# A change to a kernel

A Trainium2 kernel in raw Bass. Each change is traced through the code before it is run; then its result is given, and at the end why.

## The inputs

The reference program's inputs, by name, type and shape:

~~~text
x: float32 [8, 128, 512]
ctx_4096: float32 [8, 128, 512]
L0_attn_w_in: float32 [1284, 512]
L0_attn_conv_w: float32 [768, 4]
L0_attn_conv_b: float32 [768]
L0_attn_A_log: float32 [4]
L0_attn_D: float32 [4]
L0_attn_dt_bias: float32 [4]
L0_attn_w_out: float32 [512, 512]
L0_attn_ln1_w: float32 [512]
L0_attn_ln2_w: float32 [512]
L0_attn_gate_w: float32 [1792, 512]
L0_attn_up_w: float32 [1792, 512]
L0_attn_down_w: float32 [512, 1792]
L0_ffn_W_up: float32 [512, 512]
L0_ffn_gate_w: float32 [4, 512]
L0_ffn_expert_bias: float32 [4]
L0_ffn_lora_A: float32 [4, 8, 512]
L0_ffn_lora_B: float32 [4, 512, 8]
~~~

## The kernel

This version passes the check below. Parts that the changes do not touch are left out, as marked.

~~~python
from contextlib import ExitStack
import concourse.bass as bass
from concourse import mybir
F32 = mybir.dt.float32
F32R = mybir.dt.float32r
BF16 = mybir.dt.bfloat16
ALU = mybir.AluOpType
ACT = mybir.ActivationFunctionType
AX = mybir.AxisListType
LN_EXP = "natural_log_exp_and_others"
P = 128
D = 512
DC = D // P
B = 8
L = 128
TOK = B * L
HALF = TOK // 2
HB = B // 2
H = 4
INTER = 1792
NM = INTER // P
E = 4
RANK = 8
EPS = 1e-5
FUTURE = 1e30
CH = 1024
N_IN = 11
N_CONV = 6
IN_CHUNKS = (N_IN + 1) // 2
OUT_CHUNK = IN_CHUNKS
GU_CHUNK = OUT_CHUNK + 2
LOOP_CHUNK = GU_CHUNK + 2
N_CHUNKS = LOOP_CHUNK + 3 * (NM // 2)
RAW = 3
SEGS = ((0, 8), (8, 10), (10, 12), (12, 14))
END_SEGS = ((0, 7), (7, 8), (8, 9), (9, 10), (10, 14))
IN_ORDER = ((0, 0), (1, 0), (0, 1), (1, 1)) + tuple((m, hf) for m in range(2, N_IN) for hf in range(2))
N_CONST = 11
def raw_slot(n):
    return (n - LOOP_CHUNK) % RAW
def build(nc, x, ctx, ctxT, wstream, conv_w, conv_b, a_log, d_skip, dt_bias, ln1_w, ln2_w,
          gate_lora, expert_bias, lora_b, out):
    es = ExitStack()
    with es:
        def sb(name, shape, dt=F32):
            return es.enter_context(nc.sbuf_tensor(name, shape, dt))
        def sem(name):
            return es.enter_context(nc.semaphore(name))
        cols_t = sb("cols", [P, 2 * 2 * DC * HALF], F32R)
        cols = cols_t[:, :].rearrange("p (b s n) -> p b s n", b=2, s=2)
# ... lines 51 to 115 left out
        bank = [es.enter_context(nc.psum_tensor(f"bank{i}", [P, D], F32)) for i in range(8)]
# ... lines 117 to 127 left out
        w_hi = sem("w_hi")
        w_lo = sem("w_lo")
        ring_lo = sem("ring_lo")
        sq1, lr1, rs1, hn1 = sem("sq1"), sem("lr1"), sem("rs1"), sem("hn1")
# ... lines 132 to 140 left out
        sq2, lr2, rs2, hn2 = sem("sq2"), sem("lr2"), sem("rs2"), sem("hn2")
        h2_ps, h2_hi, h2_lo = sem("h2_ps"), sem("h2_hi"), sem("h2_lo")
        gu_done, sg_ok, hid_ok = sem("gu_done"), sem("sg_ok"), sem("hid_ok")
        lb_ok = sem("lb_ok")
        hid_hi, hid_lo, down_ps = sem("hid_hi"), sem("hid_lo"), sem("down_ps")
        ln_u, ln_st, ln_mv, ln_log, ln_rs, ln_out = (
            [sem(f"ln{i}_{what}") for i in (1, 2, 3)] for what in ("u", "st", "mv", "log", "rs", "out"))
        q_ps, q_ok, sc_ps, mx_ok, ex_ok = sem("q_ps"), sem("q_ok"), sem("sc_ps"), sem("mx_ok"), sem("ex_ok")
        rinv_ok, exT_ps, exT_ok, pv_ps = sem("rinv_ok"), sem("exT_ps"), sem("exT_ok"), sem("pv_ps")
        x2_ps, x2_ok, x2_hi, x2_lo = sem("x2_ps"), sem("x2_ok"), sem("x2_hi"), sem("x2_lo")
        route_ps, lg_step, z_step, zm_ok = sem("route_ps"), sem("lg_step"), sem("z_step"), sem("zm_ok")
        zmT_ps, zmT_ok, ffn_ps = sem("zmT_ps"), sem("zmT_ok"), sem("ffn_ps")
        block = es.enter_context(nc.Block())
        def tok(b):
            return bass.ts(b, L)
        def token_cols(t, part):
            return colsT[:, t // HB, part, :, bass.ts(t % HB, P)]
        def half(hf):
            return bass.ts(hf, HALF)
        def blocks(ap):
            return ap.rearrange("p (c q) -> p c q", c=DC)
        def context(t):
            return (big[:, bass.ds(t * (NM * P), D)], big[:, bass.ds(t * (NM * P) + D, D)])
        @block.sync
        def _(sp):
            def load_chunk(n):
                sp.dma_start(raw[:, raw_slot(n), :], wstream[n]).then_inc(raw_in[raw_slot(n)], 16)
            for t in range(2):
                sp.dma_start(rows[:, t, :], x[t]).then_inc(x_in[t], 16)
            sp.dma_start(ln1r, ln1_w.partition_broadcast(P)).then_inc(ln1_in, 16)
            for t in range(2, HB):
                sp.dma_start(rows[:, t, :], x[t]).then_inc(x_in[t], 16)
            load_chunk(0)
            for dst, src in ((alog[:, :], a_log), (dtb[:, :], dt_bias), (cw[:, :, :], conv_w),
                             (cb[:, :], conv_b), (dsk[:, :], d_skip.partition_broadcast(P)),
                             (ln2r, ln2_w.partition_broadcast(P)), (ga[:, :, :], gate_lora),
                             *((lb[bass.ts(i, E * RANK), :], lora_b) for i in range(3)), (eb[:, :], expert_bias.partition_broadcast(P))):
                sp.dma_start(dst, src).then_inc(const_in, 16)
            for t in range(HB, B):
                sp.dma_start(rows[:, t, :], x[t]).then_inc(x_in[t], 16)
            load_chunk(1)
            load_chunk(2)
            for n in range(RAW, LOOP_CHUNK):
                sp.wait_ge(w_lo, n - RAW + 1)
                load_chunk(n)
            for i in range(RAW):
                sp.wait_ge(w_lo, LOOP_CHUNK + i - RAW + 1)
                load_chunk(LOOP_CHUNK + i)
            with sp.Fori(1, NM // 2) as j:
                chunks = [sp.snap(3 * j + (LOOP_CHUNK + i)) for i in range(RAW)]
                for i in range(RAW):
                    if i == 0:
                        sp.wait_ge(w_lo, j + LOOP_CHUNK)
                    else:
                        sp.wait_ge(ring_lo, 2 * j + (i - 2))
                    sp.dma_start(raw[:, i, :], wstream[bass.ds(chunks[i], 1)]
                                 .rearrange("a p n -> (a p) n")).then_inc(raw_in[i], 16)
            for t in range(B):
                sp.wait_ge(hid_lo, t + 1)
                if t >= 2:
                    sp.wait_ge(ctx_in[t % 2], 32 * (t // 2))
                keyT, key = context(t)
                sp.dma_start(keyT, ctxT[t]).then_inc(ctx_in[t % 2], 16)
                sp.dma_start(key, ctx[t]).then_inc(ctx_in[t % 2], 16)
            sp.wait_ge(stored, 16 * B)
        @block.gpsimd
        def _(pool):
            pool.memset(ident[:, :], 0.0).then_inc(pool_setup, 1)
            pool.memset(sel, 1.0).then_inc(pool_setup, 1)
            pool.wait_ge(pool_setup, 2)
            pool.affine_select(out=ident[:, :], in_=ident[:, :], compare_op=ALU.not_equal, fill=1.0,
                               base=0, pattern=[[-1, P]], channel_multiplier=1).then_inc(pool_setup, 1)
            pool.affine_select(out=sel, in_=sel, compare_op=ALU.is_equal, fill=0.0,
                               base=0, pattern=[[-1, H], [0, P]], channel_multiplier=1).then_inc(pool_setup, 1)
            pool.memset(future, 0.0).then_inc(pool_setup, 1)
            pool.wait_ge(pool_setup, 5)
            pool.tensor_copy(identb[:, :], ident[:, :]).then_inc(pool_setup, 1)
            pool.affine_select(out=future, in_=future, compare_op=ALU.is_ge, fill=FUTURE, base=0,
                               pattern=[[0, H], [1, L]], channel_multiplier=-1).then_inc(pool_setup, 1)
            for e in range(E):
                mm = pool.memset(codes[:, e:e + 1], float(E - e))
            mm.then_inc(pool_setup, 1)
            def lo_part(n, dst, hi):
                pool.wait_ge(w_hi, n + 1)
                pool.tensor_tensor(dst, raw[:, raw_slot(n), :], hi.bitcast(F32), ALU.subtract).then_inc(w_lo, 1)
            for n in range(IN_CHUNKS):
                lo_part(n, ringS[:, n % 2, 1, :], ringS[:, n % 2, 0, :])
                if n == 0:
                    pool.wait_ge(const_in, 16 * N_CONST)
                    pool.tensor_copy(lbS[:, :], lb[:, :]).then_inc(lb_ok, 1)
                    pool.wait_ge(lb_ok, 1)
                    third = slice(2 * E * RANK, 3 * E * RANK)
                    pool.tensor_tensor(lbS[third, :], lb[third, :], lbS[third, :].bitcast(F32), ALU.subtract) \
                        .then_inc(lb_ok, 1)
                    pool.wait_ge(lb_ok, 2)
            def skip(b):
                d = dec[:, b % 2, :, :]
                if b == 0:
                    pool.wait_ge(vec_setup, 2)
                pool.wait_ge(att_ok, H * (b + 1))
                pool.tensor_tensor(d, d, dI, ALU.add).then_inc(attd_ok, 1)
            def residual(b):
                pool.wait_ge(h_ok, b + 1)
                pool.tensor_tensor(rows[:, b, :], rows[:, b, :], acc[:, b % 2, :], ALU.add).then_inc(hx_ok, 1)
            skip(0)
            skip(1)
            for i in range(2):
                lo_part(OUT_CHUNK + i, wdS[:, 1, bass.ts(i, CH)], wdS[:, 0, bass.ts(i, CH)])
            for b in range(B + 1):
                if b + 2 < B:
                    skip(b + 2)
                if b >= 1:
                    residual(b - 1)
                if b == 4:
                    for i in range(2):
                        lo_part(GU_CHUNK + i, ringS[:, i, 1, :], ringS[:, i, 0, :])
            pool.memset(zm, 0.0).then_inc(zm_clear, 1)
            with pool.Fori(0, NM // 2) as j:
                pool.wait_ge(w_hi, 3 * j + (LOOP_CHUNK + 1))
                pool.tensor_tensor(wdS_t[:, bass.ds(j * CH + NM * D, CH)], raw[:, 0, :],
                                   wdS_t[:, bass.ds(j * CH, CH)].bitcast(F32), ALU.subtract).then_inc(w_lo, 1)
        N_DVE_IP = 2 + 2 * N_CONV
        IN_BANK = [2 + n % 6 if n <= N_DVE_IP else (7, 2, 3, 4)[(n - N_DVE_IP - 1) % 4] for n in range(2 * N_IN)]
        def conv_product(i):
            return IN_ORDER.index((1 + i // 2, i % 2))
        def three_pass(pe, ps, a_hi, a_lo, b_hi, b_lo, first, last):
            pe.matmul(ps, a_hi, b_lo, start=first, stop=False)
            pe.matmul(ps, a_hi, b_hi, start=False, stop=False)
            return pe.matmul(ps, a_lo, b_hi, start=False, stop=last)
        @block.tensor
        def _(pe):
            def turn_h(t):
                pe.wait_ge(hn1, t + 1)
                if t >= 2:
                    pe.wait_ge(hT_lo, t - 1)
                for c in range(DC):
                    mm = pe.transpose(bank[t % 2][:, bass.ts(c, P)], hn[:, t % 2, bass.ts(c, P)], ident[:, :])
                mm.then_inc(hT_ps, 1)
            def in_proj(n, parts=1, part=0):
                m, hf = IN_ORDER[n]
                width = HALF // parts
                pe.wait_ge(w_lo, m // 2 + 1)
                pe.wait_ge(hT_lo, HB * hf + (part + 1) * HB // parts)
                for before in range(n - 1, -1, -1):
                    if IN_BANK[before] == IN_BANK[n]:
                        if before < N_DVE_IP:
                            pe.wait_ge(ip_used, before + 1)
                        else:
                            pe.wait_ge(z_done, before - N_DVE_IP + 1)
                        break
                w = ringS[:, (m // 2) % 2, :, bass.ts(m % 2, D)]
                q = bass.ts(part, width)
                for c in range(DC):
                    mm = three_pass(pe, bank[IN_BANK[n]][:, bass.ts(part, width)], w[:, 0, bass.ts(c, P)],
                                    w[:, 1, bass.ts(c, P)], colsT[:, hf, 0, c, q], colsT[:, hf, 1, c, q],
                                    c == 0, c == DC - 1)
                if part == parts - 1:
                    mm.then_inc(ip_done, 1)
            def scores_of(b):
                pe.wait_ge(cs_ok, b + 1)
                if b >= 2:
                    pe.wait_ge(dec_exp, H * (b - 1))
                pe.matmul(bank[b % 2][:, :], identb[:, :], future, start=True, stop=False)
                for h in range(H):
                    pe.matmul(bank[b % 2][:, bass.ts(h, L)], sel[:, h, :], negcs[:, tok(b)],
                              start=False, stop=(h == H - 1))
                pe.wait_ge(cv_done, 2 * N_CONV - 1 + b // HB)
                if b == 0:
                    pe.wait_ge(ip_used, N_DVE_IP)
                else:
                    pe.wait_ge(xb_ok, b)
                pe.transpose(bank[5][:, 0:P], xT[:, tok(b)], ident[:, :])
                pe.transpose(bank[5][:, P:P + H], negcs[:, tok(b)], ident[0:H, 0:H])
                pe.transpose(bank[5][:, P + H:P + 2 * H], dt_row[:, tok(b)], ident[0:H, 0:H])
                if b >= 1:
                    pe.wait_ge(att_ok, H * b)
                pe.matmul(bank[6][:, :], bT[:, tok(b)], cT[:, :, tok(b)], start=True, stop=True).then_inc(s1_done, 1)
            def y_of(b):
                pe.wait_ge(attd_ok, b + 1)
                pe.wait_ge(xb_ok, b + 1)
                if b >= 1:
                    pe.wait_ge(y_gated, b)
                else:
                    pe.wait_ge(z_done, 6)
                pe.matmul(bank[7][:, :], xb[:, b % 2, 0:P], dec[:, b % 2, :, :], start=True, stop=True) \
                    .then_inc(y_ps, 1)
            def out_proj(b):
                if b == 0:
                    pe.wait_ge(w_lo, OUT_CHUNK + 2)
                    pe.wait_ge(z_done, 2 * H)
                pe.wait_ge(y_lo, b + 1)
                if b >= 2:
                    pe.wait_ge(h_ok, b - 1)
                for c in range(DC):
                    mm = three_pass(pe, bank[2 + b % 2][:, :], token_cols(b, 0)[:, c, :], token_cols(b, 1)[:, c, :],
                                    wdS[:, 0, bass.ts(c, D)], wdS[:, 1, bass.ts(c, D)], c == 0, c == DC - 1)
                mm.then_inc(op_done, 1)
            def turn_h2(b, bk):
                pe.wait_ge(hn2, b + 1)
                if b >= 1:
                    pe.wait_ge(h2_lo, b if bk == 4 else B - 2)
                for c in range(DC):
                    mm = pe.transpose(bank[bk][:, bass.ts(c, P)], acc[:, b % 2, bass.ts(c, P)], ident[:, :])
                mm.then_inc(h2_ps, 1)
            def gate_up(par, hf):
                for g in range(2):
                    for c in range(DC):
                        col = g * D + c * P
                        mm = three_pass(pe, bank[4 * par + 2 * hf + g][:, :],
                                        ringS[:, par, 0, col:col + P], ringS[:, par, 1, col:col + P],
                                        colsT[:, hf, 0, c, :], colsT[:, hf, 1, c, :], c == 0, c == DC - 1)
                mm.then_inc(gu_done, 1)
            def keep_warm(count, bk, weights, values):
                for _ in range(count):
                    pe.matmul(bank[bk][:, :], weights, values, start=True, stop=True)
            zeros = (7, idle[:, 0, 0:P], idle)
            WARM = (4, 4, 2, 2, 2)
            pe.wait_ge(idle_ok, 1)
            keep_warm(12, *zeros)
            pe.wait_ge(pool_setup, 8)
            turn_h(0)
            turn_h(1)
            keep_warm(WARM[0], *zeros)
            turn_h(2)
            keep_warm(WARM[1], *zeros)
            in_proj(0, 2, 0)
            turn_h(3)
            in_proj(1, 2, 0)
            keep_warm(WARM[2], *zeros)
            in_proj(0, 2, 1)
            turn_h(4)
            in_proj(1, 2, 1)
            turn_h(5)
            keep_warm(WARM[3], *zeros)
            turn_h(6)
            in_proj(2, 2, 0)
            turn_h(7)
            in_proj(3, 2, 0)
            keep_warm(WARM[4], *zeros)
            in_proj(2, 2, 1)
            in_proj(3, 2, 1)
            scores_after = {N_DVE_IP + 2: 0, N_DVE_IP + 4: 1, N_DVE_IP + 7: 2}
            for n in range(4, 2 * N_IN):
                in_proj(n)
                if n in scores_after:
                    scores_of(scores_after[n])
            for b in range(B + 1):
                if b < B:
                    y_of(b)
                if 3 <= b < B - 2:
                    scores_of(b + 2)
                if b >= 3:
                    turn_h2(b - 3, 4)
                if b >= 1:
                    out_proj(b - 1)
                if 1 <= b < 3:
                    scores_of(b + 2)
            pe.wait_ge(w_lo, LOOP_CHUNK)
            pe.wait_ge(h2_lo, B - 2)
            gate_up(0, 0)
            turn_h2(B - 2, 6)
            turn_h2(B - 1, 7)
            gate_up(1, 0)
            pe.wait_ge(h2_lo, B)
            gate_up(0, 1)
            gate_up(1, 1)
            with pe.Fori(1, NM // 2) as j:
                for hf in range(2):
                    for par in range(2):
                        if hf == 0:
                            pe.wait_ge(ring_lo, 2 * j + (par - 1))
                        pe.wait_ge(hid_ok, 4 * j + (2 * hf + par - 3))
                        gate_up(par, hf)
            def down(t, par, seg, first_use, segs=SEGS):
                k0, k1 = segs[seg]
                if k0 == 0:
                    pe.wait_ge(hid_lo, t + 1)
                    if not first_use:
                        pe.wait_ge(ln_u[0], t - 1)
                for k in range(k0, k1):
                    mm = three_pass(pe, bank[par][:, :], hidS[:, par, 0, bass.ts(k, P)],
                                    hidS[:, par, 1, bass.ts(k, P)], wdS[:, 0, bass.ts(k, D)],
                                    wdS[:, 1, bass.ts(k, D)], k == 0, k == NM - 1)
                if k1 == NM:
                    mm.then_inc(down_ps, 1)
            def turn_x1(t):
                pe.wait_ge(ln_out[0], t + 1)
                for c in range(DC):
                    mm = pe.transpose(bank[2][:, bass.ts(c, P)], u1[:, bass.ts(c, P)], ident[:, :])
                mm.then_inc(q_ps, 1)
            def attend(t, par):
                pe.wait_ge(q_ok, t + 1)
                pe.wait_ge(ctx_in[par], 16 * (t + 2 - par))
                keyT, _ = context(t)
                for c in range(DC):
                    mm = pe.matmul(bank[4][:, 0:P], qT[:, bass.ts(c, P)], blocks(keyT)[:, c, :],
                                   start=(c == 0), stop=(c == DC - 1))
                mm.then_inc(sc_ps, 1)
            def turn_ex(t):
                pe.wait_ge(ex_ok, t + 1)
                pe.transpose(bank[4][:, P:2 * P], ex, ident[:, :]).then_inc(exT_ps, 1)
            def mix(t):
                pe.wait_ge(exT_ok, t + 1)
                _, key = context(t)
                pe.matmul(bank[5][:, :], exT, key, start=True, stop=True).then_inc(pv_ps, 1)
            def turn_x2(t, par):
                pe.wait_ge(ln_out[1], t + 1)
                for c in range(DC):
                    mm = pe.transpose(bank[3][:, bass.ts(c, P)], u2[:, par, bass.ts(c, P)], ident[:, :])
                mm.then_inc(x2_ps, 1)
            def route(t, bk=7):
                pe.wait_ge(x2_ok, t + 1)
                for c in range(DC):
                    mm = pe.matmul(bank[bk][:, 0:E + E * RANK], x2T[:, bass.ts(c, P)], ga[:, c, :],
                                   start=(c == 0), stop=(c == DC - 1))
                mm.then_inc(route_ps, 1)
            def base(t, first_use=False, bk=6):
                pe.wait_ge(x2_lo, t + 1)
                if first_use:
                    pe.wait_ge(ring_lo, NM)
                elif bk == 6:
                    pe.wait_ge(ln_u[2], t)
                for c in range(DC):
                    b_, q = c // 2, bass.ts(c % 2, P)
                    three_pass(pe, bank[bk][:, :], x2S[:, b_, 0, q], x2S[:, b_, 1, q],
                               ringS[:, c // 2, 0, bass.ts(c % 2, D)], ringS[:, c // 2, 1, bass.ts(c % 2, D)],
                               c == 0, False)
            def turn_z(t):
                pe.wait_ge(zm_ok, t + 1)
                pe.transpose(bank[7][:, P:2 * P], zm, ident[:, :]).then_inc(zmT_ps, 1)
            def lora(t, bk=6):
                pe.wait_ge(zmT_ok, t + 1)
                pe.matmul(bank[bk][:, :], zmT[:, :], lbS[:, :], start=False, stop=True).then_inc(ffn_ps, 1)
            def tail(t, par, d=True, a=True, f=True, first_d=False, first_f=False):
                if d:
                    down(t, par, 0, first_d)
                if a:
                    turn_x1(t - 1)
                if f:
                    turn_x2(t - 2, par)
                if d:
                    down(t, par, 1, first_d)
                if a:
                    attend(t - 1, 1 - par)
                if f:
                    route(t - 2)
                    base(t - 2, first_f)
                if a:
                    turn_ex(t - 1)
                if d:
                    down(t, par, 2, first_d)
                if f:
                    turn_z(t - 2)
                if a:
                    mix(t - 1)
                if d:
                    down(t, par, 3, first_d)
                if f:
                    lora(t - 2)
            pe.wait_ge(w_lo, LOOP_CHUNK + NM // 2)
            pe.wait_ge(lb_ok, 2)
            tail(0, 0, a=False, f=False, first_d=True)
            tail(1, 1, f=False, first_d=True)
            tail(2, 0, first_f=True)
            with pe.Fori(1, B // 2 - 1) as j:
                tail(2 * j + 1, 1)
                tail(2 * j + 2, 0)
            last = B - 1
            down(last, 1, 0, False, END_SEGS)
            turn_x1(last - 1)
            turn_x2(last - 2, 1)
            down(last, 1, 1, False, END_SEGS)
            attend(last - 1, 0)
            down(last, 1, 2, False, END_SEGS)
            turn_ex(last - 1)
            down(last, 1, 3, False, END_SEGS)
            mix(last - 1)
            down(last, 1, 4, False, END_SEGS)
            route(last - 2)
            base(last - 2)
            turn_x2(last - 1, 0)
            turn_x1(last)
            turn_z(last - 2)
            attend(last, 1)
            lora(last - 2)
            turn_ex(last)
            route(last - 1)
            mix(last)
            base(last - 1)
            turn_x2(last, 1)
            keep_warm(4, 2, wdS[:, 0, 0:P], wdS[:, 0, 0:D])
            turn_z(last - 1)
            route(last, bk=1)
            lora(last - 1)
            base(last, bk=0)
            turn_z(last)
            lora(last, bk=0)
        @block.scalar
        def _(act):
            def hi_part(n, dst):
                landed = sum(raw_slot(i) == raw_slot(n) for i in range(n + 1))
                act.wait_ge(raw_in[raw_slot(n)], 16 * landed)
                act.activation(dst, raw[:, raw_slot(n), :], ACT.Copy).then_inc(w_hi, 1)
            def ring_hi(n):
                if n >= 2:
                    act.wait_ge(ip_done, 4 * (n - 1))
                hi_part(n, ringS[:, n % 2, 0, :])
            def squares(i, t, src, squared):
                act.activation(sq_out, src, ACT.Square, accum_out=ssq[:, i, t:t + 1]).then_inc(squared, 1)
            def rms(i, t0, t1, squared, logged, done):
                r = rst[:, i, t0:t1]
                act.wait_ge(squared, t1)
                act.activation(r, ssq[:, i, t0:t1], ACT.Ln, bias=epsc[:, :], scale=1.0 / D).then_inc(logged, t1 - t0)
                act.wait_ge(logged, t1)
                act.activation(r, r, ACT.Exp, scale=-0.5).then_inc(done, t1 - t0)
            def norm1(t0, t1):
                for t in range(t0, t1):
                    act.wait_ge(x_in[t], 16)
                    if t:
                        act.wait_ge(sq1, t)
                    squares(0, t, rows[:, t, :], sq1)
                if t0 == 0:
                    act.wait_ge(vec_setup, 1)
                rms(0, t0, t1, sq1, lr1, rs1)
            def hi_of_hT(t):
                act.wait_ge(hT_ps, t + 1)
                act.activation(token_cols(t, 0), blocks(bank[t % 2][:, :]), ACT.Copy).then_inc(hT_hi, 1)
            def softplus(hf):
                v = negcs[:, half(hf)]
                act.wait_ge(sp_step, 3 * (hf + 1))
                act.activation(v, v, ACT.Exp).then_inc(sp_exp, 1)
                act.wait_ge(sp_exp, hf + 1)
                act.activation(v, v, ACT.Ln, bias=onec[0:H, :]).then_inc(sp_ln, 1)
            def conv_last_tap(i):
                m, n = i // 2, conv_product(i)
                act.wait_ge(ip_done, n + 1)
                if i >= 2:
                    act.wait_ge(cv_done, i - 1)
                act.activation(acc[:, i % 2, :], bank[IN_BANK[n]][:, :], ACT.Identity,
                               bias=cb[:, m:m + 1], scale=cw[:, m, 3:4]).then_inc(cv_init, 1)
            def conv_silu(i):
                m, hf = i // 2, i % 2
                act.wait_ge(cv_tap, 3 * (i + 1))
                dst = xT[:, half(hf)] if m == 0 else bT[:, half(hf)] if m == 1 else cT[:, m - 2, half(hf)]
                act.activation(dst, acc[:, i % 2, :], ACT.Silu).then_inc(cv_done, 1)
            def z_silu(i):
                n = N_DVE_IP + i
                act.wait_ge(ip_done, n + 1)
                if i == 0:
                    act.wait_ge(lb_ok, 2)
                act.activation(szT[:, i // 2, half(i % 2)], bank[IN_BANK[n]][:, :], ACT.Silu).then_inc(z_done, 1)
            def decay(b):
                act.wait_ge(s1_done, b + 1)
                if b >= 2:
                    act.wait_ge(y_ps, b - 1)
                act.activation(xb[:, b % 2, :], bank[5][:, 0:P + 2 * H], ACT.Copy).then_inc(xb_ok, 1)
                act.wait_ge(xb_ok, b + 1)
                for h in range(H):
                    act.activation(dec[:, b % 2, h, :], bank[b % 2][:, bass.ts(h, L)], ACT.Exp,
                                   bias=xb[:, b % 2, P + h:P + h + 1], scale=-1.0).then_inc(dec_exp, 1)
            def hi_of_y(b):
                act.wait_ge(y_gated, b + 1)
                act.activation(token_cols(b, 0), blocks(hn[:, b % 2, :]), ACT.Copy).then_inc(y_hi, 1)
            def norm2(b):
                act.wait_ge(h_ok, b + 1)
                squares(1, b, acc[:, b % 2, :], sq2)
                rms(1, b, b + 1, sq2, lr2, rs2)
            def hi_of_h2(b, bk):
                act.wait_ge(h2_ps, b + 1)
                act.activation(token_cols(b, 0), blocks(bank[bk][:, :]), ACT.Copy).then_inc(h2_hi, 1)
            act.preload_act_table_set(LN_EXP)
            norm1(0, 2)
            norm1(2, HB)
            hi_of_hT(0)
            hi_part(0, ringS[:, 0, 0, :])
            hi_of_hT(1)
            hi_of_hT(2)
            norm1(HB, HB + 2)
            hi_of_hT(3)
            norm1(HB + 2, B)
            ring_hi(1)
            for t in range(HB, B):
                hi_of_hT(t)
            conv_last_tap(0)
# ... lines 625 to 660 left out
            def sg(v, par, hf, first_use):
                act.wait_ge(gu_done, v + 1)
                if not first_use:
                    act.wait_ge(hid_ok, v - 1)
                act.activation(hn[:, par, :], bank[4 * par + 2 * hf][:, :], ACT.Silu).then_inc(sg_ok, 1)
            landed = [sum(raw_slot(n) == i for n in range(LOOP_CHUNK)) for i in range(RAW)]
            def loop_hi(j, i, dst):
                act.wait_ge(raw_in[i], 16 * j + 16 * (landed[i] + 1))
                act.activation(dst, raw[:, i, :], ACT.Copy).then_inc(w_hi, 1)
            def pair(j, first_use, last=False):
                sg(4 * j, 0, 0, first_use)
                sg(4 * j + 1, 1, 0, first_use)
                loop_hi(j, 0, wdS_t[:, bass.ds(j * CH, CH)])
                if last:
                    act.wait_ge(hid_ok, 2 * NM - 2)
                    act.activation(hidS[:, 0, 0, :], big[:, 0:NM * P], ACT.Copy).then_inc(hid_hi, 1)
                sg(4 * j + 2, 0, 1, False)
                loop_hi(j, 1, ringS[:, 0, 0, :])
                sg(4 * j + 3, 1, 1, False)
# ... lines 680 to 686 left out
            def split_hid(t, par, first_use=False):
                if not first_use:
                    act.wait_ge(down_ps, t - 1)
                act.activation(hidS[:, par, 0, :], big[:, bass.ds(t * (NM * P), NM * P)], ACT.Copy) \
                    .then_inc(hid_hi, 1)
            def rstd(i, t, slot=None):
                k = i if slot is None else slot
                act.wait_ge(ln_mv[i], t + 1)
                act.activation(lrs[:, k:k + 1], mv[:, k, 1:2], ACT.Ln, bias=epsc[:, :]).then_inc(ln_log[i], 1)
                act.wait_ge(ln_log[i], t + 1)
                act.activation(lrs[:, k:k + 1], lrs[:, k:k + 1], ACT.Exp, scale=-0.5).then_inc(ln_rs[i], 1)
            def store(t, u=u3):
                act.wait_ge(ln_out[2], t + 1)
                act.dma_start(out[bass.ds(t, 1)].rearrange("a p n -> (a p) n"), u).then_inc(stored, 16)
            def copy_q(t):
                act.wait_ge(q_ps, t + 1)
                act.activation(qT, bank[2][:, :], ACT.Copy).then_inc(q_ok, 1)
            def copy_x2(t):
                act.wait_ge(x2_ps, t + 1)
                act.activation(x2T, bank[3][:, :], ACT.Copy).then_inc(x2_ok, 1)
            def exp_scores(t):
                act.wait_ge(mx_ok, t + 1)
                act.activation(ex, bank[4][:, 0:P], ACT.Exp, bias=sm[:, 0:1], accum_out=sm[:, 1:2]) \
                    .then_inc(ex_ok, 1)
                act.wait_ge(exT_ps, t + 1)
                act.activation(exT, bank[4][:, P:2 * P], ACT.Copy).then_inc(exT_ok, 1)
            def copy_z(t):
                act.wait_ge(zmT_ps, t + 1)
                act.activation(zmT[:, :], bank[7][0:3 * E * RANK, P:2 * P], ACT.Copy).then_inc(zmT_ok, 1)
# ... lines 716 to 766 left out
        def _(v):
# ... lines 768 to 771 left out
            def norm1(t):
                v.wait_ge(rs1, t + 1)
                if t == 0:
                    v.wait_ge(ln1_in, 16)
                if t >= 2:
                    v.wait_ge(hT_ps, t - 1)
                v.scalar_tensor_tensor(out=hn[:, t % 2, :], in0=rows[:, t, :], scalar=rst[:, 0, t:t + 1],
                                       in1=ln1r, op0=ALU.mult, op1=ALU.mult).then_inc(hn1, 1)
            def low(t, src, hi_ready, done):
                v.wait_ge(hi_ready, t + 1)
                v.tensor_tensor(token_cols(t, 1), blocks(src), token_cols(t, 0).bitcast(F32),
                                ALU.subtract).then_inc(done, 1)
            def low1(t):
                low(t, bank[t % 2][:, :], hT_hi, hT_lo)
            for t0 in (0, HB):
                norm1(t0)
                for t in range(t0 + 1, t0 + HB):
                    norm1(t)
                    low1(t - 1)
                low1(t0 + HB - 1)
            def softplus_in(hf):
                n = IN_ORDER.index((0, hf))
                dst, n_ps = negcs[:, half(hf)], bank[IN_BANK[n]][0:H, :]
                v.wait_ge(ip_done, n + 1)
                if hf == 0:
                    v.wait_ge(const_in, 16 * N_CONST)
                v.tensor_scalar(dt_row[:, half(hf)], n_ps, dtb[:, 0:1], 0.0, ALU.add, ALU.max).then_inc(sp_step, 1)
                v.tensor_scalar(dst, n_ps, dtb[:, 0:1], None, ALU.add).then_inc(sp_step, 1)
                v.wait_ge(sp_step, 3 * hf + 2)
                v.scalar_tensor_tensor(out=dst, in0=dst, scalar=-1.0, in1=dst, op0=ALU.mult, op1=ALU.min) \
                    .then_inc(sp_step, 1)
                v.sem_inc(ip_used, 1)
            def time_steps(hf):
                h_ = half(hf)
                v.wait_ge(sp_ln, hf + 1)
                v.tensor_tensor(dt_row[:, h_], dt_row[:, h_], negcs[:, h_], ALU.add).then_inc(dt_ok, 1)
                v.wait_ge(dt_ok, hf + 1)
                v.wait_ge(expa_ok, 1)
                v.tensor_scalar(negcs[:, h_], dt_row[:, h_], expa[:, 0:1], None, ALU.mult).then_inc(a_ok, 1)
                v.wait_ge(a_ok, hf + 1)
                for b in range(HB * hf, HB * (hf + 1)):
                    v.tensor_tensor_scan(negcs[:, tok(b)], ones[:, :], negcs[:, tok(b)], 0.0,
                                         ALU.mult, ALU.add).then_inc(cs_ok, 1)
            def conv_taps(i):
                m = i // 2
                src = bank[IN_BANK[conv_product(i)]][:, :].rearrange("p (b q) -> p b q", b=HB)
                dst = acc[:, i % 2, :].rearrange("p (b q) -> p b q", b=HB)
                v.wait_ge(cv_init, i + 1)
                for s in range(1, 4):
# ... lines 821 to 835 left out
            for h in range(H):
                mm = v.tensor_scalar(dI[:, h, :], ident[:, :], dsk[:, h:h + 1], None, ALU.mult)
            mm.then_inc(vec_setup, 1)
            time_steps(1)
            def att(b):
                v.wait_ge(dec_exp, H * (b + 1))
                for h in range(H):
                    v.scalar_tensor_tensor(out=dec[:, b % 2, h, :], in0=bank[6][:, bass.ts(h, L)],
                                           scalar=xb[:, b % 2, P + H + h:P + H + h + 1],
                                           in1=dec[:, b % 2, h, :], op0=ALU.mult, op1=ALU.mult).then_inc(att_ok, 1)
            def gate_y(b):
                v.wait_ge(y_ps, b + 1)
                if b == 0:
                    v.wait_ge(z_done, 2 * H)
                v.tensor_tensor(blocks(hn[:, b % 2, :]), blocks(bank[7][:, :]), szT[:, :, tok(b)], ALU.mult) \
                    .then_inc(y_gated, 1)
            def add_h(b):
                v.wait_ge(op_done, b + 1)
                if b >= 2:
                    v.wait_ge(h2_ps, b - 1)
                v.tensor_tensor(acc[:, b % 2, :], bank[2 + b % 2][:, :], rows[:, b, :], ALU.add).then_inc(h_ok, 1)
            def norm2(b):
                v.wait_ge(rs2, b + 1)
                v.wait_ge(hx_ok, b + 1)
                v.scalar_tensor_tensor(out=acc[:, b % 2, :], in0=acc[:, b % 2, :], scalar=rst[:, 1, b:b + 1],
                                       in1=ln2r, op0=ALU.mult, op1=ALU.mult).then_inc(hn2, 1)
            att(0)
            att(1)
            for b in range(B + 1):
# ... lines 865 to 867 left out
                if b >= 3:
                    low(b - 3, bank[4][:, :], h2_hi, h2_lo)
                if b >= 2:
                    norm2(b - 2)
# ... lines 872 to 875 left out
            norm2(B - 1)
            low(B - 2, bank[6][:, :], h2_hi, h2_lo)
            low(B - 1, bank[7][:, :], h2_hi, h2_lo)
            def hidden(n, m, par, hf):
                dst = hid[:, HB * hf:HB * (hf + 1), bass.ds(m * P, P)]
                v.wait_ge(sg_ok, n + 1)
                v.tensor_tensor(dst, blocks(hn[:, par, :]), blocks(bank[4 * par + 2 * hf + 1][:, :]), ALU.mult) \
                    .then_inc(hid_ok, 1)
            def ring_low(j, par):
                v.wait_ge(w_hi, 3 * j + (LOOP_CHUNK + par + 2))
                v.tensor_tensor(ringS[:, par, 1, :], raw[:, par + 1, :], ringS[:, par, 0, :].bitcast(F32),
                                ALU.subtract).then_inc(ring_lo, 1)
            def pair(j, last=False):
                hidden(4 * j, 2 * j, 0, 0)
                hidden(4 * j + 1, 2 * j + 1, 1, 0)
                if last:
                    v.wait_ge(hid_hi, 1)
                    v.tensor_tensor(hidS[:, 0, 1, :], big[:, 0:NM * P], hidS[:, 0, 0, :].bitcast(F32),
                                    ALU.subtract).then_inc(hid_lo, 1)
                hidden(4 * j + 2, 2 * j, 0, 1)
                ring_low(j, 0)
                hidden(4 * j + 3, 2 * j + 1, 1, 1)
# ... lines 898 to 902 left out
            def split_hid(t, par):
                v.wait_ge(hid_hi, t + 1)
                v.tensor_tensor(hidS[:, par, 1, :], big[:, bass.ds(t * (NM * P), NM * P)],
                                hidS[:, par, 0, :].bitcast(F32), ALU.subtract).then_inc(hid_lo, 1)
            def moments(i, t, u, slot=None):
                k = i if slot is None else slot
                v.wait_ge(ln_u[i], t + 1)
                v.bn_stats(stats[:, k, :], u).then_inc(ln_st[i], 1)
                v.wait_ge(ln_st[i], t + 1)
                v.bn_aggr(mv[:, k, :], stats[:, k, :]).then_inc(ln_mv[i], 1)
            def normed(i, t, u, slot=None):
                k = i if slot is None else slot
                v.wait_ge(ln_rs[i], t + 1)
                v.tensor_scalar(u, u, mv[:, k, 0:1], lrs[:, k:k + 1], ALU.subtract, ALU.mult).then_inc(ln_out[i], 1)
# ... lines 917 to 939 left out
            def add_mlp(t, par):
                v.wait_ge(down_ps, t + 1)
                v.tensor_tensor(u1, bank[par][:, :], rows[:, bass.ds(t, 1), :].rearrange("p a n -> p (a n)"),
                                ALU.add).then_inc(ln_u[0], 1)
            def add_ffn(t, par, u=u3, bk=6, stored_tiles=None):
                v.wait_ge(ffn_ps, t + 1)
                if stored_tiles is not None:
                    v.wait_ge(stored, 16 * stored_tiles)
                v.tensor_tensor(u, bank[bk][:, :], u2[:, par, :], ALU.add).then_inc(ln_u[2], 1)
            def split_x2(t):
                v.wait_ge(x2_ok, t + 1)
                src = x2T.rearrange("p (b n) -> p b n", b=2)
                v.tensor_copy(x2S[:, :, 0, :], src).then_inc(x2_hi, 1)
                v.wait_ge(x2_hi, t + 1)
                v.tensor_tensor(x2S[:, :, 1, :], src, x2S[:, :, 0, :].bitcast(F32), ALU.subtract).then_inc(x2_lo, 1)
            def row_max(t):
                v.wait_ge(sc_ps, t + 1)
                v.tensor_reduce(sm[:, 0:1], bank[4][:, 0:P], AX.X, ALU.max, negate=True).then_inc(mx_ok, 1)
            def add_attention(t, par):
                v.wait_ge(ex_ok, t + 1)
                v.reciprocal(sm[:, 2:3], sm[:, 1:2]).then_inc(rinv_ok, 1)
                v.wait_ge(rinv_ok, t + 1)
                v.wait_ge(pv_ps, t + 1)
                v.scalar_tensor_tensor(out=u2[:, par, :], in0=bank[5][:, :], scalar=sm[:, 2:3], in1=u1,
                                       op0=ALU.mult, op1=ALU.add).then_inc(ln_u[1], 1)
# ... lines 965 to 1029 left out
def kernel(**inputs):
# ... lines 1031 to 1034 left out
    def stationary(wT):
        return wT.reshape(DC, P, -1, P).transpose(2, 1, 0, 3).reshape(-1, P, D)
# ... lines 1037 to 1043 left out
    def pairs(blocks):
        return blocks.reshape(-1, 2, P, D).transpose(0, 2, 1, 3).reshape(-1, P, CH)
# ... lines 1046 to 1066 left out
    for name, a in ins.items():
        arrays[name] = np.ascontiguousarray(a)
        args.append(nc.dram_tensor(name, a.shape, F32, kind="ExternalInput").ap())
    args.append(nc.dram_tensor("out", (B, L, D), F32, kind="ExternalOutput").ap())
# ... lines 1071 to 1074 left out
~~~

## The check

Each version is built for the chip and then run in the instruction-level simulator with its race detector on. The run must end, and the outputs must be finite and agree with the reference within bounds. A version can fail by a data race, a semaphore race, a deadlock, NaN or inf, wrong values, a read of memory that it has not written, or a refusal by the build. The simulator fills memory that was never written with NaN and refuses most reads of bytes that still belong to an earlier tile.

## Change 1, to the kernel above

~~~diff
--- before.py
+++ after.py
@@ -342,14 +342,15 @@
                 for c in range(DC):
                     mm = pe.transpose(bank[bk][:, bass.ts(c, P)], acc[:, b % 2, bass.ts(c, P)], ident[:, :])
                 mm.then_inc(h2_ps, 1)
-            def gate_up(par, hf):
-                for g in range(2):
+            def gate_up(par, hf, parts=(0, 1)):
+                for g in parts:
                     for c in range(DC):
                         col = g * D + c * P
                         mm = three_pass(pe, bank[4 * par + 2 * hf + g][:, :],
                                         ringS[:, par, 0, col:col + P], ringS[:, par, 1, col:col + P],
                                         colsT[:, hf, 0, c, :], colsT[:, hf, 1, c, :], c == 0, c == DC - 1)
-                mm.then_inc(gu_done, 1)
+                if g == 1:
+                    mm.then_inc(gu_done, 1)
             def keep_warm(count, bk, weights, values):
                 for _ in range(count):
                     pe.matmul(bank[bk][:, :], weights, values, start=True, stop=True)
@@ -389,18 +390,23 @@
                     y_of(b)
                 if 3 <= b < B - 2:
                     scores_of(b + 2)
+                if b == B - 1:
+                    pe.wait_ge(w_lo, LOOP_CHUNK)
+                    pe.wait_ge(h2_lo, HB)
+                    gate_up(0, 0, (0,))
+                if b == B:
+                    gate_up(0, 0, (1,))
                 if b >= 3:
                     turn_h2(b - 3, 4)
                 if b >= 1:
                     out_proj(b - 1)
                 if 1 <= b < 3:
                     scores_of(b + 2)
-            pe.wait_ge(w_lo, LOOP_CHUNK)
             pe.wait_ge(h2_lo, B - 2)
-            gate_up(0, 0)
+            gate_up(1, 0, (0,))
             turn_h2(B - 2, 6)
             turn_h2(B - 1, 7)
-            gate_up(1, 0)
+            gate_up(1, 0, (1,))
             pe.wait_ge(h2_lo, B)
             gate_up(0, 1)
             gate_up(1, 1)
~~~

### Trace

1. The hunks in order.
 - Hunk 1: `gate_up` gets `parts=(0, 1)`. It still writes `bank[4 * par + 2 * hf + g]` and reads `ringS[:, par]` and `colsT[:, hf]`. `gu_done` is incremented only `if g == 1`.
 - Hunk 2a: at b = 7, after `y_of(7)`, come waits on `w_lo` and `h2_lo`, then `gate_up(0, 0, (0,))` into bank 0.
 - Hunk 2b: at b = 8, `gate_up(0, 0, (1,))` into bank 1 runs before `turn_h2(5, 4)` and `out_proj(7)`, with `gu_done` +1.
 - Hunk 2c: the old `w_lo` wait after the loop is removed. `gate_up(1, 0, (0,))` into bank 4 precedes `turn_h2(6, 6)`, and `gate_up(1, 0, (1,))` into bank 5 follows `turn_h2(7, 7)`.

2. `gu_done` count. Calls with the default parts end with g = 1, so each gives one increment. Calls (0, 0, (0,)) and (1, 0, (0,)) give none, and their (1,) halves give one each. The order stays: value 1 for (0,0), 2 for (1,0), 3 for (0,1), 4 for (1,1). `sg(v)` waits `gu_done` at v + 1. The Trainium skill's TensorE page says matmuls start and complete in program order, so an increment on the g = 1 matmul also covers the earlier g = 0 half. The count closes.

3. Accumulation flags. Each half is a whole group on its own bank: `c == 0` starts it and `c == DC - 1` stops it, 12 matmuls. Bank 0's group ends before anything else of b = 7 is issued. The Trainium skill's PSUM page says a first matmul clears only its own bank × quadrants, so bank 4's or 6's later starts do not touch bank 0. No other PE instruction writes bank 0 or 1 before `gate_up` in the `Fori`. Closed.

4. Is bank 0 free at b = 7, and bank 1 at b = 8? `scores_of` is issued with `b + 2`: in the second form, b = 3, 4, 5 give tiles 5, 6, 7. The last users are tile 6 on bank 0 and tile 7 on bank 1. Their readers are the `decay` exponentials, `dec_exp` up to 32. `y_of(7)` waits `attd_ok` 8. `skip(7)` gives that after `att_ok` 32, and `att(7)` waits `dec_exp` 32. `y_of(7)` is ahead on the PE queue, so both banks are fully read. Closed by `pe.wait_ge(attd_ok, b + 1)`.

5. Are the weights there? LOOP_CHUNK = 6 + 2 + 2 = 10. The wait is `w_lo` 10, which covers chunks 8 and 9, in `ringS[:, 0]` and `ringS[:, 1]`. Pool is the only incrementer, one per chunk. Both `hi` parts are covered because `lo_part` waits `w_hi` n + 1. The wait at b = 7 also serves the `par` = 1 calls after the loop, since PE waits are in program order. Removing the later wait loses nothing.

6. Can the `w_lo` 10 wait at b = 7 hang? Pool does the GU chunks at its b = 4, after `residual(3)`. `skip(7)` comes at Pool's b = 5, later on the same queue. `y_of(7)` already needs `attd_ok` 8 from `skip(7)`. Each Pool `lo_part` has been issued by then, and its inputs depend on nothing behind `y_of(7)` on PE: `skip(7)` could otherwise not have been reached in the old order either. The ACT lines that give `w_hi` 9 and 10 are left out, but Pool cannot pass to `skip(7)` without them. No new cycle.

7. Can the `h2_lo` HB = 4 wait hang? It needs `low(3)` on DVE, which needs `turn_h2(3, 4)`, issued on PE at b = 6. The old next instruction after `y_of(7)` was `turn_h2(4, 4)`, which waits `h2_lo` at b = 4 as well (`b if bk == 4`). The same value was already demanded at the same place in the queue. Closed by that line.

8. Are the columns right? `gate_up(0, 0)` reads `colsT[:, 0]`, tiles 0 to 3. `h2_lo` 4 means the low parts of tiles 0 to 3, and each `low` waits `h2_hi`. Tiles 4 to 7 lie in `colsT[:, 1]`, so `hi_of_y(7)` and the remaining h2 splits write the other half. `out_proj` of tiles 0 to 3 was issued before the transposes of those tiles. No later printed write through `token_cols` goes to half 0. Closed.

9. What did the old late `gu_done` 1 protect? Formerly it followed `out_proj(7)`, hence `y_lo` 8. Now it follows only `out_proj(6)`. `sg(0, 0, 0, True)` waits `gu_done` 1 and writes `hn[:, 0, :]` without a `hid_ok` wait. Does DVE still read `hn[:, 0]`? `gate_y(b)` puts y in `hn[:, b % 2]`, so slot 0 last holds tile 6. `out_proj(6)`, at b = 7, waits `y_lo` 7, so the low pass over tile 6 is done before `gate_up(0, 0, (1,))` at b = 8. Slot 1 holds tile 7. `sg(1, 1, 0, True)` writes it after `gu_done` 2, which comes after `out_proj(7)` and its `y_lo` 8. Both slots close, by parity.

10. Does anything else ride on the early `gu_done` 1? In ACT's `pair(0)`, `loop_hi(0, 0, wdS_t...)` overwrites `wdS[:, 0, 0:1024]`, which `out_proj(7)` reads. Its place is after `sg(1, ...)`, hence after `gu_done` 2, hence after `out_proj(7)` completes. The Pool low copy then waits `w_hi` 11. `ringS[:, 0, 0]` is overwritten only after `sg(2)`, `gu_done` 3, the second and last read of the pair's par 0 weights. `ringS[:, 1]` likewise follows `sg(3)`. DVE's `hidden(0)` is queued after `low(7)`, which needs `turn_h2(7, 7)`, so its writes to `hid` do not move before any of the loop's reads.

11. Bank 4 for `gate_up(1, 0, (0,))`. Its last use is `turn_h2(5, 4)` at b = 8, read by `hi_of_h2` on ACT and `low(5)` on DVE. `pe.wait_ge(h2_lo, B - 2)` asks for 6, which is `low(5)`, itself after `h2_hi` 6. Both readers are done. Closed.

12. Bank 5 for `gate_up(1, 0, (1,))`: the last writer is `scores_of(7)` and its reader `decay(7)` gives `xb_ok` 8, waited by `y_of(7)`. Bank 6's `turn_h2(6, 6)` follows `att(7)`'s reads (`att_ok` 32). Bank 7's `turn_h2(7, 7)` waits `hn2` 8, which runs through `op_done` 8 and `gate_y(7)`. `gate_up(0, 1)` on banks 2 and 3 still follows `h2_lo` 8, behind `add_h(7)`.

13. Is a new cycle made after the loop? `turn_h2(6, 6)` waits `hn2` 7 and `h2_lo` 6, neither of which needs `gu_done` 2 through printed lines. ACT's placement of `sg(0)` is in the left-out lines, but `gu_done` 1 still arrives before `turn_h2(6)`, as before. `gu_done` 2 still arrives after `turn_h2(7)`, as before. So no ACT order that worked is now blocked.

14. Weighing. No fault is found. The riskiest new access is the earlier release of `sg(0)` onto `hn[:, 0]` before `y_lo` 8. It is closed by `pe.wait_ge(y_lo, b + 1)` in `out_proj(6)` and by slot parity. The left-out ACT and DVE loop lines leave a small residue, chiefly a scratch use of bank 0 or 1 that is not printed. The forecast is a pass.

Verdict before the run: it passes the check (chance of passing: 91 in 100).

### Result

The version passed the check.

## Why change 1 passed

A near version failed with a data race:

~~~text
RaceCondition: Single-core race (core 0)
READ(cols) without proper synchronization with prior op WRITE(cols) which is DVE instruction #137, but this READ is only synchronized with DVE instructions through #135.
Prior Instruction I-2721 : DVE TensorTensor wait:S[h2_hi]>=4 out=[dt.float32r@cols_set+2432:[[8192, 128], [512, 4], [1, 128]]] in=[dt.float32@bank4_set:[[512, 128], [1, 512]], dt.float32@cols_set+384:[[8192, 128], [512, 4], [1, 128]]] op=AluOpType.subtract  update:S[h2_lo]++1
[cut]
~~~

From that version to this one:

~~~diff
--- before.py
+++ after.py
@@ -393,4 +393,5 @@
                 if b == B - 1:
                     pe.wait_ge(w_lo, LOOP_CHUNK)
+                    pe.wait_ge(h2_lo, HB)
                     gate_up(0, 0, (0,))
                 if b == B:
~~~

The easiest place to break is `gate_up(0, 0, (0,))`, moved to b = 7. It reads `colsT[:, 0]`, high and low parts of tiles 0 to 3, the last of which DVE writes in `low(3, ...)`. The added `pe.wait_ge(h2_lo, HB)` asks for 4, exactly that write.

The near version lacks only this line. Its message names the write: DVE, wait `h2_hi`>=4, input from `bank4`, output at `cols_set+2432` = 2048 + 384, which is the low part of tile 3. The READ's instruction is cut, so the reader is likely the early `gate_up`. Without the line, the last `h2_lo` wait before it on PE is that of `turn_h2(3, 4)`, value 3. The wait for 4 in `turn_h2(4, 4)` comes behind the moved matmuls. In the kernel before the change, `pe.wait_ge(h2_lo, B - 2)` stood before the whole of `gate_up(0, 0)`.

The deciding rule comes from the message: the reader must be synchronized with the DVE write itself.

The rest holds too. `attd_ok` 8 frees banks 0 and 1, `w_lo` 10 covers the weights, and `gu_done` still counts one per full pair. Pages agree that TensorE matmuls complete in program order. The effect of the near version on a chip is not run.

The trace in hindsight. Steps 7 and 8 decided it: the wait for `h2_lo` 4 adds no cycle, and it covers tiles 0 to 3. The near version's message confirms that this wait is necessary. Step 14 ranked the early release of `hn[:, 0]` as riskiest; the near run shows only the `h2_lo` wait to be load-bearing and does not test that release. Steps 6, 9, 10 and 13 leaned partly on left-out lines: the ACT lines that give `w_hi` 9 and 10, the ACT order around `sg`, the DVE line that raises `y_lo`, and the copy into `ringS[:, 1]`. The pass settles these doubts for the simulator's check only.

To carry over. When matmuls are hoisted above a later semaphore wait, find the last writer of every tile they read, low parts included, and check that a wait that covers that write precedes them on the same engine.
